# A change to a kernel

A Trainium2 kernel in Tile. Each change is traced through the code before it is run; then its result is given, and at the end why.

## The inputs

From the reference program:

~~~python
kernel_name = 'mk_hybrid_d1_jaxref_r4_5baa11'
~~~

The reference program's inputs, by name, type and shape:

~~~text
L0_attn_a_x: float32 [1, 4096, 256]
L0_attn_a_Wi: float32 [256, 256]
L0_attn_a_bi: float32 [256]
L0_attn_a_Wf: float32 [256, 256]
L0_attn_a_bf: float32 [256]
L0_attn_a_Wo: float32 [256, 256]
L0_attn_a_bo: float32 [256]
L0_attn_a_Ws: float32 [256, 256]
L0_attn_a_bs: float32 [256]
L0_attn_a_gamma: float32 [256]
L0_attn_a_beta: float32 [256]
L0_attn_b_Wq: float32 [256, 256]
L0_attn_b_bq: float32 [256]
L0_attn_b_Wk: float32 [256, 256]
L0_attn_b_bk: float32 [256]
L0_attn_b_Wv: float32 [256, 256]
L0_attn_b_bv: float32 [256]
L0_attn_b_Wo: float32 [256, 256]
L0_attn_b_bo: float32 [256]
L0_ffn_W_r: float32 [256, 256]
L0_ffn_W_k: float32 [256, 256]
L0_ffn_W_v: float32 [256, 256]
L0_ffn_mu_r: float32 [256]
L0_ffn_mu_k: float32 [256]
~~~

## The kernel

This version passes the check below.

~~~python
from contextlib import ExitStack
import numpy as np
import concourse.bass as bass
import concourse.tile as tile
from concourse import mybir
from concourse.masks import make_identity
from concourse._compat import with_exitstack
F32 = mybir.dt.float32
F32R = mybir.dt.float32r
BF16 = mybir.dt.bfloat16
AF = mybir.ActivationFunctionType
ALU = mybir.AluOpType
AX = mybir.AxisListType
PSUM = bass.MemoryType.PSUM
DRAM = bass.MemoryType.DRAM
P = 128
T = 4096
D = 256
NB = 8
QB = 512
HB = 256
HD = 16
NG = 4
EPS = 1e-5
NEG = -3e38
RINGS = 6, 8
SETS = 2, 3
EARLY = 3
PACE = 40, 60, 200
FIRST = [0, 1], [2, 3], [4, 5, 6]
PRESET = 30
LAG = 8
MARGIN = 12
VW = 16 * (HD + 1) + 15
@with_exitstack
def hybrid_kernel(ctx: ExitStack, tc: tile.TileContext, x, w_s4, w_ffn, w_att, cvec, rvec, out):
    nc = tc.nc
    consts = ctx.enter_context(tc.tile_pool(name="consts", bufs=1))
    dram = ctx.enter_context(tc.tile_pool(name="dram", bufs=1, space=DRAM))
    small = ctx.enter_context(tc.tile_pool(name="small", bufs=2))
    att = ctx.enter_context(tc.tile_pool(name="att", bufs=1))
    psum = ctx.enter_context(tc.tile_pool(name="psum", bufs=1, space=PSUM))
    BI, BF, BO, BS, MUR, MUK, BQ, BK = range(8)
    GAM, BET, BV, BOA = range(4)
    WI, WF, WO, WS = range(4)
    WR, WK, WV = range(3)
    AQ, AK, AV, AO = range(4)
    nh = QB // HB * NB
    nj = HB // P
    kd = [dram.tile([8, 2, 48, QB], F32, name=f"kd{b}") for b in range(NB)]
    qd = [dram.tile([8, 2, 48, QB], F32, name=f"qd{b}") for b in range(NB)]
    vd = [dram.tile([P, 4, VW], F32, name=f"vd{b}") for b in range(NB)]
    x2d = [dram.tile([P, nj, D], F32, name=f"x2d{h}") for h in range(nh)]
    od = [dram.tile([P, 4, D], F32, name=f"od{b}") for b in range(NB)]
    turns = {"st": FIRST[0], "mx": FIRST[1], "o": [7], "dense": [5, 6, 0, 3, 1, 4, 2]}
    taken = dict.fromkeys(turns, 0)
    def bank(who, shape, name):
        i = turns[who][taken[who] % len(turns[who])]
        taken[who] += 1
        return psum.tile(shape, F32, tag=f"b{i}", name=name)
    def set_turns(who, banks):
        turns[who], taken[who] = banks, 0
    ident = consts.tile([P, P], F32, name="ident")
    make_identity(nc, ident)
    cv = consts.tile([P, 8, 2], F32, name="cv")
    nc.scalar.dma_start(cv, cvec)
    rv = consts.tile([P, 4, D], F32, name="rv")
    hb = consts.tile([P, 3, 2], F32, name="hb")
    nc.vector.tensor_scalar(hb, cv[:, 0:3, :], 0.5, None, ALU.mult)
    omu = consts.tile([P, 2, 2], F32, name="omu")
    nc.vector.tensor_scalar(omu, cv[:, MUR:MUK + 1, :], -1.0, 1.0, ALU.mult, ALU.add)
    mhalf = consts.tile([P, 4], F32, name="mhalf")
    nc.gpsimd.memset(mhalf, -0.5)
    carry = [consts.tile([P, 2, 1], F32, name=f"carry{i}") for i in range(2)]
    for t in carry:
        nc.gpsimd.memset(t, 0.0)
    ident_bf = consts.tile([P, P], BF16, name="ident_bf")
    nc.vector.tensor_copy(ident_bf, ident)
    mask_bf = consts.tile([P, P], BF16, name="mask_bf")
    nc.gpsimd.memset(mask_bf, 0.0)
    nc.gpsimd.affine_select(mask_bf, mask_bf, [[-1, P]], ALU.is_ge, NEG, base=0, channel_multiplier=1)
    class Dense:
        def __init__(self, work, bufs, who):
            self.work, self.bufs, self.who = work, bufs, who
        def tile(self, shape, tag, name, dtype=F32):
            return self.work.tile(shape, dtype, tag=tag, bufs=self.bufs.get(tag, 1), name=name)
        def parts(self, tag, n):
            return self.tile([P, 2, 2, HB], tag, f"{tag}_{n}", F32R)
        def copy(self, dst, src):
            if state["max"] == len(units) - 1:
                nc.vector.tensor_copy(dst, src)
            else:
                nc.scalar.copy(dst, src)
        def split_weights(self, pool, src, name, eng, raw="u"):
            hi = pool.tile([P, 2, D], F32R, name=f"{name}_hi")
            lo = pool.tile([P, 2, D], F32R, name=f"{name}_lo")
            raw = self.tile([P, 2, D], raw, f"{name}_raw")
            eng.dma_start(raw, src)
            nc.scalar.copy(hi, raw)
            nc.vector.tensor_tensor(lo, raw, hi.bitcast(F32), ALU.subtract)
            return hi, lo
        def normalise(self, dst, src, n):
            mv = small.tile([P, nj, 2], F32, tag=f"mv{n[0]}", name=f"mv_{n}")
            for j in range(nj):
                st = small.tile([P, 6], F32, tag=f"st{n[0]}", name=f"st_{n}_{j}")
                nc.vector.bn_stats(st, src[:, j])
                nc.vector.bn_aggr(mv[:, j], st)
            rs = small.tile([P, nj], F32, tag=f"rs{n[0]}", name=f"rs_{n}")
            nc.gpsimd.tensor_scalar(rs, mv[:, :, 1], EPS, None, ALU.add)
            nc.gpsimd.tensor_tensor(rs, rs, mhalf[:, 0:nj], ALU.pow)
            nm = small.tile([P, nj], F32, tag=f"nm{n[0]}", name=f"nm_{n}")
            nc.vector.scalar_tensor_tensor(nm, mv[:, :, 0], -1.0, rs, ALU.mult, ALU.mult)
            for j in range(nj):
                if state["max"] == len(units) - 1:
                    nc.vector.tensor_scalar(dst[:, j], src[:, j], rs[:, j:j + 1], nm[:, j:j + 1], ALU.mult, ALU.add)
                else:
                    nc.scalar.activation(dst[:, j], src[:, j], AF.Identity, bias=nm[:, j:j + 1], scale=rs[:, j:j + 1])
        def turn(self, src, n):
            ps = bank(self.who, [P, 2, HB], f"tp_{n}")
            for c in range(2):
                for j in range(nj):
                    nc.tensor.transpose(ps[:, c, j * P:(j + 1) * P], src[:, j, c * P:(c + 1) * P], ident)
            return ps
        def split(self, t, src, eng):
            self.copy(t[:, 0], src)
            eng.tensor_tensor(t[:, 1], src, t[:, 0].bitcast(F32), ALU.subtract)
        def turn_split(self, src, tag, n):
            t = self.parts(tag, n)
            self.split(t, self.turn(src, n), nc.vector)
            return t
        def project(self, w, t, n):
            ps = bank(self.who, [P, 2, HB], f"pj_{n}")
            terms = [(a, b, c) for c in range(2) for a, b in ((0, 0), (1, 0), (0, 1))]
            for e in range(2):
                for i, (a, b, c) in enumerate(terms):
                    nc.tensor.matmul(ps[:, e], w[a][:, c, e * P:(e + 1) * P], t[:, b, c], start=(i == 0), stop=(i == 5))
            return ps
        def project_tok(self, t, w, n):
            ps = bank(self.who, [P, nj, D], f"pt_{n}")
            terms = [(a, b, c) for c in range(2) for a, b in ((0, 0), (1, 0), (0, 1))]
            for j in range(nj):
                for k, (a, b, c) in enumerate(terms):
                    nc.tensor.matmul(ps[:, j], t[:, b, c, j * P:(j + 1) * P], w[a][:, c], start=(k == 0), stop=(k == 5))
            return ps
        def ffn(self, dst, src, which, w, n):
            u = self.tile([P, nj, D], "u", f"fu_{n}")
            self.normalise(u, src, f"f{n}")
            ut = self.tile([P, 2, HB + 1], "fut", f"fut_{n}")
            nc.gpsimd.tensor_copy(ut[:, :, 0:1], carry[which])
            self.copy(ut[:, :, 1:HB + 1], self.turn(u, f"f{n}"))
            yield
            nc.gpsimd.tensor_copy(carry[which], ut[:, :, HB:HB + 1])
            mixed = {}
            for m in (1, 0):
                mx = self.tile([P, 2, HB], "mx", f"mx{m}_{n}")
                for c in range(2):
                    if state["max"] == len(units) - 1:
                        nc.vector.tensor_scalar(mx[:, c], ut[:, c, 0:HB], omu[:, m, c:c + 1], None, ALU.mult)
                    else:
                        nc.scalar.activation(mx[:, c], ut[:, c, 0:HB], AF.Copy, scale=omu[:, m, c:c + 1])
                    nc.vector.scalar_tensor_tensor(mx[:, c], ut[:, c, 1:HB + 1], cv[:, MUR + m, c:c + 1], mx[:, c],
                                                   ALU.mult, ALU.add)
                mixed[m] = self.parts(f"mix{m}", n)
                self.split(mixed[m], mx, nc.gpsimd)
            ps = self.project(w[WK], mixed[1], f"k{n}")
            k = self.tile([P, 2, HB], "k", f"k_{n}")
            nc.scalar.activation(k, ps, AF.Relu)
            nc.vector.tensor_tensor(k, k, k, ALU.mult)
            ka = self.parts("ka", n)
            self.split(ka, k, nc.vector)
            yield
            ps = self.project_tok(mixed[0], w[WR], f"r{n}")
            r = self.tile([P, nj, D], "r", f"r_{n}")
            nc.scalar.activation(r, ps, AF.Tanh, scale=0.5)
            yield
            ps = self.project_tok(ka, w[WV], f"v{n}")
            nc.vector.scalar_tensor_tensor(r, r, 1.0, ps, ALU.add, ALU.mult)
            nc.vector.scalar_tensor_tensor(dst, r, 0.5, src, ALU.mult, ALU.add)
    def in_periods(order, n):
        running = {}
        for k in range(n + max(d for _, d in order)):
            for stage, d in order:
                h = k - d
                if 0 <= h < n:
                    if (stage, h) not in running:
                        running[stage, h] = stage(h)
                    while next(running[stage, h], None) is False:
                        yield False
                    yield
    ring, sets = [], []
    def add_tiles(pool, nring, nsets):
        for _ in range(nsets):
            i = add_tiles.sets
            add_tiles.sets += 1
            qs = [pool.tile([P, QB], F32R, name=f"q{i}{h}") for h in range(4)]
            for t in qs:
                nc.gpsimd.memset(t.bitcast(F32), 0.0)
            sets.append(qs)
        for _ in range(nring):
            i = add_tiles.ring
            add_tiles.ring += 1
            kt = pool.tile([P, 2, QB], F32R, name=f"kr{i}")
            nc.gpsimd.memset(kt.bitcast(F32), 1.0)
            ring.append((kt, pool.tile([P, 4, 83], F32, name=f"vr{i}")))
    add_tiles.sets = add_tiles.ring = 0
    mst = [att.tile([P, 4, 32], F32, name=f"mst{i}") for i in range(2)]
    units = [(g, b) for b in range(min(EARLY, NB)) for g in range(NG)]
    units += [(g, b) for g in range(NG) for b in range(EARLY, NB)]
    kv, qset = {}, {}
    pieces = {"n": 0}
    ready = {}
    state = {"searched": 0, "loaded": 0, "max": -1, "main": -1, "credit": 0.0, "fill": 0.0, "ahead": False, "p": 0}
    last_pe = [None]
    later = []
    def in_turn(ins):
        if last_pe[0] is not None:
            tc.add_manual_dep(ins.ins, last_pe[0].ins.name, mybir.DependencyInfo(
                mybir.DependencyClass.NoSync, mybir.DependencyReason.DATA), reason="in_turn")
        last_pe[0] = ins
    def load_ahead():
        while state["loaded"] < len(units):
            g, b = units[state["loaded"]]
            missing = [c for c in range(b + 1) if (g, c) not in kv]
            if b not in ready or len(ring) < len(missing) or not sets:
                return
            for c in missing:
                kt, v = kv[g, c] = ring.pop(0)
                for half in range(2):
                    nc.sync.dma_start(kt[64 * half + 2:64 * half + 50].bitcast(F32),
                                      kd[c][2 * g:2 * g + 2, half].rearrange("a r t -> r a t"))
            qs = qset[g, b] = sets.pop(0)
            for h in range(4):
                r0 = 64 * (h % 2)
                nc.gpsimd.memset(qs[h][r0:r0 + 2].bitcast(F32), 0.0)
                nc.sync.dma_start(qs[h][r0 + 2:r0 + 50].bitcast(F32), qd[b][2 * g + h // 2, h % 2])
            for c in missing:
                nc.sync.dma_start(kv[g, c][1], vd[c][:, :, 68 * g:68 * g + 83])
            state["loaded"] += 1
    def unit_max(g, b):
        n = f"{g}{b}"
        qs = qset[g, b]
        mp = small.tile([P, 16, 8], F32, tag="mp", name=f"mp{n}")
        for h in range(4):
            for j in range(4):
                q = qs[h][:, j * P:(j + 1) * P]
                for c in range(b + 1):
                    ps = bank("mx", [P, QB], f"mx{n}_{h}_{j}_{c}")
                    keys = kv[g, c][0][:, h // 2]
                    w = QB
                    if c < b:
                        in_turn(nc.tensor.matmul(ps, q, keys, start=True, stop=True))
                    else:
                        w = (j + 1) * P
                        w2 = max(w, 256)
                        in_turn(nc.tensor.matmul(ps[:, 0:w2], q, keys[:, 0:w2], start=True, stop=False))
                        in_turn(nc.tensor.matmul(ps[:, w - P:w], ident_bf, mask_bf, start=False, stop=True))
                    nc.vector.tensor_reduce(mp[:, 4 * j + h, c:c + 1], ps[:, 0:w], AX.X, ALU.max)
                    yield
        m = small.tile([P, 4, 4], F32, tag="m", name=f"m{n}")
        nc.vector.tensor_reduce(m.rearrange("p a b -> p (a b)"), mp[:, :, 0:b + 1], AX.X, ALU.max)
        ms = mst[units.index((g, b)) % 2]
        hi = small.tile([P, 4, 4], F32R, tag="mhi", name=f"mhi{n}")
        nc.vector.tensor_scalar(hi, m, -1.0, None, ALU.mult)
        nc.vector.tensor_copy(ms[:, :, 0:8:2], hi.bitcast(F32))
        nc.vector.scalar_tensor_tensor(ms[:, :, 1:8:2], m, -1.0, hi.bitcast(F32), ALU.mult, ALU.subtract)
        def finish():
            pt = bank("mx", [P, QB], f"mt{n}")
            for j in range(4):
                in_turn(nc.tensor.transpose(pt[0:32, j * P:(j + 1) * P], ms[:, j], ident))
            mr = small.tile([8, QB], F32R, tag="mr", bufs=1, name=f"mr{n}")
            nc.scalar.copy(mr, pt[0:8])
            for h in range(4):
                r0 = 64 * (h % 2)
                nc.sync.dma_start(qs[h][r0:r0 + 2].bitcast(F32), mr[2 * h:2 * h + 2].bitcast(F32))
        later.append([6, (g, b), finish])
    def all_max():
        for i, (g, b) in enumerate(units):
            while state["loaded"] <= i or (not state["ahead"] and pieces["n"] < ready[b] + LAG):
                yield False
            for _ in unit_max(g, b):
                yield True
            state["max"] = i
    stream = all_max()
    def search(n):
        for _ in range(n):
            more = next(stream, False)
            state["searched"] += more
            if not more:
                return False
        return True
    def pass_time(upto=None):
        for item in list(later):
            item[0] -= 1
            if item[0] <= 0 or item[1] == upto:
                later.remove(item)
                item[2]()
    fillers = []
    front_pools, back_pools = ExitStack(), ExitStack()
    late = {}
    def widen():
        if not late:
            front_pools.close()
            late["more"] = back_pools.enter_context(tc.tile_pool(name="more", bufs=1, reuse_waits="tile"))
            late["back"] = back_pools.enter_context(tc.tile_pool(name="back", bufs=1, reuse_waits="tile"))
            add_tiles(late["more"], RINGS[1], SETS[1])
            state["ahead"] = True
            load_ahead()
    def fill(n):
        for _ in range(n):
            while fillers:
                try:
                    if next(fillers[0]) is not False:
                        pieces["n"] += 1
                    break
                except StopIteration:
                    fillers.pop(0)
            if not fillers:
                if len(turns["mx"]) < 4:
                    set_turns("mx", [3, 4, 5, 6])
                    set_turns("st", [0, 1, 2])
                    widen()
                return
            load_ahead()
    weights = [(att, f"p{i}") for i in range(3)]
    def unit_main(i, search_rate, fill_rate):
        g, b = units[i]
        n = f"{g}{b}"
        qs = qset[g, b]
        o = bank("o", [P, QB], f"o{n}")
        nk = 4 * b + 4
        pend = []
        batch = len(weights) // 2
        def values(i, kb, kj, q0, p):
            for h in range(4):
                in_turn(nc.tensor.matmul(o[32 * h:32 * h + 32, q0:], kv[g, kb][1][:, kj, 17 * h:17 * h + 32],
                                         p[:, h, q0:], start=(i == 0), stop=(i == nk - 1), tile_position=(0, 32 * h)))
        order = list(range(4 * b, nk)) + list(range(4 * b))
        for i, kt in enumerate(order):
            kb, kj = divmod(kt, 4)
            q0 = kj * P if kb == b else 0
            s0 = min(q0, 256)
            pool, tag = weights[state["p"] % len(weights)]
            state["p"] += 1
            p = pool.tile([P, 4, QB], F32, tag=tag, name=f"p{n}_{kt}")
            for h in range(4):
                st = bank("st", [P, QB], f"s{n}_{kt}_{h}")
                in_turn(nc.tensor.matmul(st[:, s0:], kv[g, kb][0][:, h // 2, kj * P:(kj + 1) * P], qs[h][:, s0:],
                                         start=True, stop=True))
                state["credit"] += search_rate(4 * i + h)
                k = int(state["credit"])
                state["credit"] -= k
                search(k)
                state["fill"] += fill_rate(4 * i + h)
                k = int(state["fill"])
                state["fill"] -= k
                fill(k)
                pass_time()
                nc.scalar.activation(p[:, h, q0:], st[:, q0:], AF.Exp, scale=0.25)
            if kb == b:
                nc.gpsimd.affine_select(p[:, :, q0:q0 + P], p[:, :, q0:q0 + P], [[0, 4], [1, P]], ALU.is_ge, 0.0,
                                        base=0, channel_multiplier=-1)
            pend.append((i, kb, kj, q0, p))
            if len(pend) >= 2 * batch:
                for args in pend[:batch]:
                    values(*args)
                del pend[:batch]
        for args in pend:
            values(*args)
        ot = att.tile([P, QB], F32, tag="ot", name=f"ot{n}")
        nc.scalar.copy(ot, o)
        def finish():
            pt = bank("mx", [P, 4, P], f"ott{n}")
            for j in range(4):
                in_turn(nc.tensor.transpose(pt[:, j], ot[:, j * P:(j + 1) * P], ident))
            ptv = pt.rearrange("p j (h w) -> p j h w", w=32)
            rc = small.tile([P, 4, 4], F32, tag="rc", name=f"rc{n}")
            nc.vector.reciprocal(rc, ptv[:, :, :, 16])
            if g == NG - 1 and b in whole:
                oa = whole[b][:, :, 64 * g:64 * g + 64]
            else:
                oa = att.tile([P, 4, 64], F32, tag="oa", bufs=2, name=f"oa{n}")
            nc.vector.tensor_tensor(oa.rearrange("p j (h w) -> p j h w", w=16), ptv[:, :, :, 0:16],
                                    rc.unsqueeze(3).to_broadcast([P, 4, 4, 16]), ALU.mult)
            if b not in whole:
                nc.sync.dma_start(od[b][:, :, 64 * g:64 * g + 64], oa)
            done[b] = done.get(b, 0) + 1
        later.append([6, ("o", g, b), finish])
        sets.append(qset.pop((g, b)))
        if b < EARLY or b == NB - 1:
            ring.extend(kv.pop((g, c)) for c in range(b + 1))
        load_ahead()
    whole = {}
    done = {}
    fr = front_pools.enter_context(tc.tile_pool(name="front", bufs=1, reuse_waits="tile"))
    de = Dense(fr, {"x": 4, "hl": 2, "u": 2, "su": 3, "ut": 2, "y": 2, "x1": 2, "x2": 2, "fut": 2}, "dense")
    ws4, wffn, watt = {}, {}, {}
    xs = {}
    def load_x(h):
        if h < nh:
            xs[h] = de.tile([P, nj, D], "x", f"x_{h}")
            nc.sync.dma_start(xs[h], x[h * HB:(h + 1) * HB].rearrange("(j p) d -> p j d", p=P))
    load_x(0)
    for i, nm, eng, raw in ((WS, "ws", nc.sync, "u"), (WI, "wi", nc.scalar, "u"), (WF, "wf", nc.sync, "x1"),
                            (WO, "wo", nc.scalar, "x1")):
        ws4[i] = de.split_weights(fr, w_s4[:, i], nm, eng, raw)
    nc.scalar.dma_start(rv, rvec.partition_broadcast(P))
    for h in (1, 2):
        load_x(h)
    for i, nm, raw in ((WK, "wk", "x2"), (WR, "wr", "x2"), (WV, "wv", "u")):
        wffn[i] = de.split_weights(consts, w_ffn[:, i], nm, nc.sync, raw)
    for i, nm, raw in ((AQ, "aq", "u"), (AK, "ak", "x2"), (AV, "av", "x2")):
        watt[i] = de.split_weights(fr, w_att[:, i], nm, nc.sync, raw)
    vstage = fr.tile([P, nj, VW], F32, name="vstage")
    nc.gpsimd.memset(vstage, 1.0)
    hlast = [None]
    x1s, x2s = {}, {}
    us, uts, ys = {}, {}, {}
    def enter(h):
        u = us[h] = de.tile([P, nj, D], "su", f"u_{h}")
        de.normalise(u, xs[h], f"a{h}")
        nc.gpsimd.tensor_tensor(xs[h], xs[h], rv[:, BET:BET + 1].to_broadcast([P, nj, D]), ALU.add)
        uts[h] = de.turn_split(u, "ut", f"a{h}")
        load_x(h + 3)
        yield
    def recur(h):
        ut = uts.pop(h)
        g = {}
        for i in (WS, WI, WF, WO):
            ps = de.project(ws4[i], ut, f"g{h}_{i}")
            g[i] = de.tile([P, 2, HB], "y" if i == WO else f"g{i}", f"g{i}_{h}")
            for e in range(2):
                if i == WS:
                    nc.scalar.activation(g[i][:, e], ps[:, e], AF.Tanh, bias=cv[:, BS, e:e + 1])
                else:
                    nc.scalar.activation(g[i][:, e], ps[:, e], AF.Tanh, bias=hb[:, i, e:e + 1], scale=0.5)
            if i == WI:
                nc.vector.scalar_tensor_tensor(g[WS], g[WI], 1.0, g[WS], ALU.add, ALU.mult)
            if i == WF:
                nc.gpsimd.tensor_scalar(g[WF], g[WF], 0.5, 0.5, ALU.mult, ALU.add)
                hs = de.tile([P, 2, HB], "h", f"h{h}")
                for e in range(2):
                    nc.vector.tensor_tensor_scan(hs[:, e], g[WF][:, e], g[WS][:, e],
                                                 0.0 if h == 0 else hlast[0][:, e], ALU.mult, ALU.add)
                hlast[0] = small.tile([P, 2, 1], F32, tag="hl", name=f"hl{h}")
                nc.gpsimd.tensor_copy(hlast[0], hs[:, :, HB - 1:HB])
            if i == WO:
                ys[h] = g[WO]
                nc.vector.scalar_tensor_tensor(ys[h], g[WO], 1.0, hs, ALU.add, ALU.mult)
            yield
    def leave(h):
        xt, u, y = xs.pop(h), us.pop(h), ys.pop(h)
        ps = bank("dense", [P, nj, D], f"zp_{h}")
        for j in range(nj):
            for c in range(2):
                nc.tensor.transpose(ps[:, j, c * P:(c + 1) * P], y[:, c, j * P:(j + 1) * P], ident)
        nc.vector.scalar_tensor_tensor(u, ps, 0.25, u, ALU.mult, ALU.add)
        de.normalise(u, u, f"z{h}")
        nc.gpsimd.tensor_tensor(u, u, rv[:, GAM:GAM + 1].to_broadcast([P, nj, D]), ALU.mult)
        x1s[h] = de.tile([P, nj, D], "x1", f"x1_{h}")
        nc.gpsimd.tensor_tensor(x1s[h], u, xt, ALU.add)
        yield
    def first_ffn(h):
        x2s[h] = de.tile([P, nj, D], "x2", f"x2_{h}")
        yield from de.ffn(x2s[h], x1s.pop(h), 0, wffn, f"1{h}")
        nc.sync.dma_start(x2d[h], x2s[h])
    def qkv(h):
        b, t0 = h // 2, HB * (h % 2)
        u = de.tile([P, nj, D], "u", f"u3_{h}")
        de.normalise(u, x2s.pop(h), f"c{h}")
        ut = de.turn_split(u, "u3t", f"c{h}")
        yield
        for w, bias, dst, isk in ((AK, BK, kd[b], True), (AQ, BQ, qd[b], False)):
            ps = de.project(watt[w], ut, f"qk{h}_{w}")
            for e in range(2):
                hl = de.tile([P, 2, HB], "hl", f"hl{h}_{e}_{w}", F32R)
                hi, lo = hl[:, 0], hl[:, 1]
                nc.scalar.activation(hi, ps[:, e], AF.Identity, bias=cv[:, bias, e:e + 1])
                nc.vector.scalar_tensor_tensor(lo, ps[:, e], cv[:, bias, e:e + 1], hi.bitcast(F32), ALU.add, ALU.subtract)
                for k, t in enumerate((hi, lo, hi) if isk else (hi, hi, lo)):
                    nc.sync.dma_start(
                        dst[4 * e:4 * e + 4, :, 16 * k:16 * k + 16, t0:t0 + HB].rearrange("a h r t -> (a h) r t"),
                        t.bitcast(F32))
            yield
        ps = de.project_tok(ut, watt[AV], f"v{h}")
        nc.vector.tensor_tensor(
            vstage[:, :, 0:272].rearrange("p j (h w) -> p j h w", w=17)[:, :, :, 0:16],
            ps.rearrange("p j (h w) -> p j h w", w=16),
            rv[:, BV].rearrange("p (h w) -> p h w", w=16).unsqueeze(1).to_broadcast([P, nj, 16, 16]), ALU.add)
        nc.sync.dma_start(vd[b][:, nj * (h % 2):nj * (h % 2) + nj], vstage)
        if h % 2:
            ready[b] = pieces["n"]
        yield
    E, R, L, F, Q = enter, recur, leave, first_ffn, qkv
    fillers.append(in_periods([(R, 1), (F, 3), (Q, 4), (R, 1), (F, 3), (Q, 4), (R, 1), (F, 2), (Q, 4), (R, 1),
                               (E, 0), (Q, 4), (L, 1), (F, 2)], nh))
    fill(PRESET)
    for t in mst:
        nc.gpsimd.memset(t, 0.0)
    add_tiles(att, RINGS[0], SETS[0])
    while 0 not in ready:
        fill(1)
    fill(LAG)
    load_ahead()
    set_turns("dense", FIRST[2])
    def back(bk):
        wo = bk.split_weights(late["back"], w_att[:, AO], "ao", nc.sync)
        x3s = {}
        def project_out(h):
            b, j0 = h // 2, nj * (h % 2)
            while done.get(b) != NG:
                yield False
            if b not in whole:
                whole[b] = bk.tile([P, 4, D], "oa", f"boa{b}")
                nc.sync.dma_start(whole[b], od[b])
            oa = whole[b][:, j0:j0 + nj]
            x3 = x3s[h] = bk.tile([P, nj, D], "x", f"x3{h}")
            nc.sync.dma_start(x3, x2d[h])
            oat = bk.turn_split(oa, "oat", f"o{h}")
            nc.gpsimd.tensor_tensor(x3, x3, rv[:, BOA:BOA + 1].to_broadcast([P, nj, D]), ALU.add)
            yield
            ps = bk.project_tok(oat, wo, f"ao{h}")
            nc.vector.tensor_tensor(x3, ps, x3, ALU.add)
            yield
        def second_ffn(h):
            x3 = x3s.pop(h)
            yield from bk.ffn(x3, x3, 1, wffn, f"2{h}")
            nc.sync.dma_start(out[h * HB:(h + 1) * HB].rearrange("(j p) d -> p j d", p=P), x3)
        O, F = project_out, second_ffn
        return in_periods([(F, 1), (O, 0), (F, 1), (O, 0), (F, 1), (F, 0)], nh)
    for i, (g, b) in enumerate(units):
        while state["max"] < i:
            if not search(1):
                fill(1)
            pass_time()
        pass_time((g, b))
        ns = 16 * (b + 1)
        if i == NG * EARLY - 1:
            fill(10 ** 6)
            widen()
        need = sum(16 * (c + 1) for _, c in units[:i + 2]) - state["searched"]
        rate = max((need + MARGIN) / ns, 1.0 if b >= EARLY else 0.0)
        if i == NG * EARLY:
            bk = Dense(late["back"], {"x": 2, "oa": 2}, "dense")
            fillers.append(back(bk))
        if b >= EARLY:
            busy = g == NG - 1 or g == 0 and b < EARLY + 2
            set_turns("mx", [3, 4, 5] if busy else [3, 4, 5, 6])
            set_turns("dense", [6] if busy else [])
        if b >= EARLY and g == NG - 1:
            whole[b] = bk.tile([P, 4, D], "oa", f"boa{b}")
            nc.sync.dma_start(whole[b][:, :, 0:64 * g], od[b][:, :, 0:64 * g])
        if i == len(units) - 1:
            set_turns("dense", [6, 3, 4, 5])
        if b < EARLY:
            unit_main(i, lambda k: rate, lambda k: PACE[b] / ns / NG)
        else:
            unit_main(i, lambda k: rate, lambda k: (18 if g == 0 else 14) / ns if busy else 0.0)
        state["main"] = i
    for item in list(later):
        item[2]()
    set_turns("dense", [6, 3, 4, 5, 0, 1, 2])
    while fillers:
        fill(1)
    back_pools.close()
def kernel(**inputs):
    import concourse.bacc as bacc
    from concourse.bass_utils import run_bass_kernel_spmd
    a = {k: np.asarray(v) for k, v in inputs.items()}
    def mat(w):
        return w.reshape(2, P, D).transpose(1, 0, 2)
    arrays = {
        "x": a["L0_attn_a_x"].reshape(T, D),
        "w_s4": np.stack([mat(a["L0_attn_a_" + n]) for n in ("Wi", "Wf", "Wo", "Ws")], 1),
        "w_ffn": np.stack([mat(a["L0_ffn_" + n].T) for n in ("W_r", "W_k", "W_v")], 1),
        "w_att": np.stack([mat(a["L0_attn_b_" + n].T) for n in ("Wq", "Wk", "Wv", "Wo")], 1),
        "cvec": np.stack([a[n].reshape(2, P).T for n in (
            "L0_attn_a_bi", "L0_attn_a_bf", "L0_attn_a_bo", "L0_attn_a_bs", "L0_ffn_mu_r", "L0_ffn_mu_k",
            "L0_attn_b_bq", "L0_attn_b_bk")], 1),
        "rvec": np.stack([a[n] for n in ("L0_attn_a_gamma", "L0_attn_a_beta", "L0_attn_b_bv", "L0_attn_b_bo")], 0),
    }
    nc = bacc.Bacc("TRN2", target_bir_lowering=False, num_devices=1)
    feed, args = {}, []
    for n, v in arrays.items():
        v = np.ascontiguousarray(v)
        feed[f"in_{n}_dram"] = v
        args.append(nc.dram_tensor(f"in_{n}_dram", v.shape, mybir.dt.from_np(v.dtype), kind="ExternalInput").ap())
    args.append(nc.dram_tensor("out_0_dram", (T, D), F32, kind="ExternalOutput").ap())
    with tile.TileContext(nc) as tc:
        hybrid_kernel(tc, *args)
    r = run_bass_kernel_spmd(nc, [feed], core_ids=[0])
    return r.results[0]["out_0_dram"].reshape(1, T, D)
~~~

## The check

Each version is built for the chip and then run in the instruction-level simulator with its race detector on. The run must end, and the outputs must be finite and agree with the reference within bounds. A version can fail by a data race, a semaphore race, a deadlock, NaN or inf, wrong values, a read of memory that it has not written, or a refusal by the build. The simulator fills memory that was never written with NaN and refuses most reads of bytes that still belong to an earlier tile. Tile gives a tile its slot at its first write; tiles of one tag take their slots in the order in which the code first writes them, while other ready work may be reordered; a deadlock over slots is found when the kernel is built. The race detector takes semaphore waits and drains, with what follows from them, as order. Queue order serves between TensorE's matmuls and transposes, except in the row-tile case below; on another engine it does not order a compute instruction's write after an earlier compute instruction's read, whatever the distance. It also counts as data races, when nothing orders them, two engines on one PSUM bank and 32-partition quadrant, reads included; two matmuls from different row tiles of one tiling mode into one bank and quadrant; and two Pool instructions in which different Q7 cores both read or both write the same 16 partitions, the cores being counted from each operand's start partition. A wait on an engine's compute instruction covers its earlier compute instructions. Most reads of SBUF or PSUM bytes last written under another tensor's name are refused, padding included.

## Change 1, to the kernel above

~~~diff
--- before.py
+++ after.py
@@ -28,6 +28,8 @@
 EARLY = 3
 PACE = 40, 60, 200
 FIRST = [0, 1], [2, 3], [4, 5, 6]
+FIRSTN = 5
+SECN = 13
 PRESET = 30
 LAG = 8
 MARGIN = 12
@@ -79,6 +81,10 @@
     mask_bf = consts.tile([P, P], BF16, name="mask_bf")
     nc.gpsimd.memset(mask_bf, 0.0)
     nc.gpsimd.affine_select(mask_bf, mask_bf, [[-1, P]], ALU.is_ge, NEG, base=0, channel_multiplier=1)
+    splits, firsts = [], []
+    def after(ins, first):
+        tc.add_manual_dep(ins.ins, first.ins.name, mybir.DependencyInfo(
+            mybir.DependencyClass.NoSync, mybir.DependencyReason.DATA), reason="after")
     class Dense:
         def __init__(self, work, bufs, who):
             self.work, self.bufs, self.who = work, bufs, who
@@ -87,7 +93,7 @@
         def parts(self, tag, n):
             return self.tile([P, 2, 2, HB], tag, f"{tag}_{n}", F32R)
         def copy(self, dst, src):
-            if state["max"] == len(units) - 1:
+            if light_on_dve():
                 nc.vector.tensor_copy(dst, src)
             else:
                 nc.scalar.copy(dst, src)
@@ -96,25 +102,34 @@
             lo = pool.tile([P, 2, D], F32R, name=f"{name}_lo")
             raw = self.tile([P, 2, D], raw, f"{name}_raw")
             eng.dma_start(raw, src)
-            nc.scalar.copy(hi, raw)
-            nc.vector.tensor_tensor(lo, raw, hi.bitcast(F32), ALU.subtract)
+            def split():
+                ins = nc.scalar.copy(hi, raw)
+                if name != "ws":
+                    after(ins, firsts[-1])
+                after(nc.vector.tensor_tensor(lo, raw, hi.bitcast(F32), ALU.subtract), firsts[-3])
+            splits.append(split)
             return hi, lo
         def normalise(self, dst, src, n):
             mv = small.tile([P, nj, 2], F32, tag=f"mv{n[0]}", name=f"mv_{n}")
             for j in range(nj):
                 st = small.tile([P, 6], F32, tag=f"st{n[0]}", name=f"st_{n}_{j}")
-                nc.vector.bn_stats(st, src[:, j])
+                ins = nc.vector.bn_stats(st, src[:, j])
+                if n != "a0":
+                    after(ins, firsts[0])
                 nc.vector.bn_aggr(mv[:, j], st)
             rs = small.tile([P, nj], F32, tag=f"rs{n[0]}", name=f"rs_{n}")
-            nc.gpsimd.tensor_scalar(rs, mv[:, :, 1], EPS, None, ALU.add)
+            nc.vector.tensor_scalar(rs, mv[:, :, 1], EPS, None, ALU.add)
             nc.gpsimd.tensor_tensor(rs, rs, mhalf[:, 0:nj], ALU.pow)
             nm = small.tile([P, nj], F32, tag=f"nm{n[0]}", name=f"nm_{n}")
-            nc.vector.scalar_tensor_tensor(nm, mv[:, :, 0], -1.0, rs, ALU.mult, ALU.mult)
+            ins = nc.vector.scalar_tensor_tensor(nm, mv[:, :, 0], -1.0, rs, ALU.mult, ALU.mult)
+            firsts.append(ins)
             for j in range(nj):
-                if state["max"] == len(units) - 1:
+                if light_on_dve():
                     nc.vector.tensor_scalar(dst[:, j], src[:, j], rs[:, j:j + 1], nm[:, j:j + 1], ALU.mult, ALU.add)
                 else:
-                    nc.scalar.activation(dst[:, j], src[:, j], AF.Identity, bias=nm[:, j:j + 1], scale=rs[:, j:j + 1])
+                    ins = nc.scalar.activation(dst[:, j], src[:, j], AF.Identity, bias=nm[:, j:j + 1],
+                                               scale=rs[:, j:j + 1])
+                    firsts.append(ins)
         def turn(self, src, n):
             ps = bank(self.who, [P, 2, HB], f"tp_{n}")
             for c in range(2):
@@ -123,6 +138,8 @@
             return ps
         def split(self, t, src, eng):
             self.copy(t[:, 0], src)
+            if state["main"] == len(units) - 1:
+                eng = nc.vector
             eng.tensor_tensor(t[:, 1], src, t[:, 0].bitcast(F32), ALU.subtract)
         def turn_split(self, src, tag, n):
             t = self.parts(tag, n)
@@ -154,7 +171,7 @@
             for m in (1, 0):
                 mx = self.tile([P, 2, HB], "mx", f"mx{m}_{n}")
                 for c in range(2):
-                    if state["max"] == len(units) - 1:
+                    if light_on_dve():
                         nc.vector.tensor_scalar(mx[:, c], ut[:, c, 0:HB], omu[:, m, c:c + 1], None, ALU.mult)
                     else:
                         nc.scalar.activation(mx[:, c], ut[:, c, 0:HB], AF.Copy, scale=omu[:, m, c:c + 1])
@@ -176,6 +193,8 @@
             ps = self.project_tok(ka, w[WV], f"v{n}")
             nc.vector.scalar_tensor_tensor(r, r, 1.0, ps, ALU.add, ALU.mult)
             nc.vector.scalar_tensor_tensor(dst, r, 0.5, src, ALU.mult, ALU.add)
+    def light_on_dve():
+        return state["max"] == len(units) - 1 and state["main"] < len(units) - 1
     def in_periods(order, n):
         running = {}
         for k in range(n + max(d for _, d in order)):
@@ -406,12 +425,11 @@
     nc.scalar.dma_start(rv, rvec.partition_broadcast(P))
     for h in (1, 2):
         load_x(h)
-    for i, nm, raw in ((WK, "wk", "x2"), (WR, "wr", "x2"), (WV, "wv", "u")):
-        wffn[i] = de.split_weights(consts, w_ffn[:, i], nm, nc.sync, raw)
-    for i, nm, raw in ((AQ, "aq", "u"), (AK, "ak", "x2"), (AV, "av", "x2")):
-        watt[i] = de.split_weights(fr, w_att[:, i], nm, nc.sync, raw)
     vstage = fr.tile([P, nj, VW], F32, name="vstage")
     nc.gpsimd.memset(vstage, 1.0)
+    def split_weights():
+        while splits:
+            splits.pop(0)()
     hlast = [None]
     x1s, x2s = {}, {}
     us, uts, ys = {}, {}, {}
@@ -493,7 +511,17 @@
     E, R, L, F, Q = enter, recur, leave, first_ffn, qkv
     fillers.append(in_periods([(R, 1), (F, 3), (Q, 4), (R, 1), (F, 3), (Q, 4), (R, 1), (F, 2), (Q, 4), (R, 1),
                                (E, 0), (Q, 4), (L, 1), (F, 2)], nh))
-    fill(PRESET)
+    fill(1)
+    split_weights()
+    fill(FIRSTN)
+    for i, nm, raw in ((WK, "wk", "x2"), (WR, "wr", "x2"), (WV, "wv", "u")):
+        wffn[i] = de.split_weights(consts, w_ffn[:, i], nm, nc.sync, raw)
+    split_weights()
+    fill(SECN)
+    for i, nm, raw in ((AQ, "aq", "u"), (AK, "ak", "x2"), (AV, "av", "x2")):
+        watt[i] = de.split_weights(fr, w_att[:, i], nm, nc.sync, raw)
+    split_weights()
+    fill(PRESET - 1 - FIRSTN - SECN)
     for t in mst:
         nc.gpsimd.memset(t, 0.0)
     add_tiles(att, RINGS[0], SETS[0])
@@ -504,7 +532,12 @@
     set_turns("dense", FIRST[2])
     def back(bk):
         wo = bk.split_weights(late["back"], w_att[:, AO], "ao", nc.sync)
+        split_weights()
         x3s = {}
+        def load_x2(h):
+            x3s[h] = bk.tile([P, 4, D], "oa", f"x3{h}")[:, 0:nj] if h == nh - 1 else bk.tile([P, nj, D], "x", f"x3{h}")
+            nc.sync.dma_start(x3s[h], x2d[h])
+            return x3s[h]
         def project_out(h):
             b, j0 = h // 2, nj * (h % 2)
             while done.get(b) != NG:
@@ -513,8 +546,7 @@
                 whole[b] = bk.tile([P, 4, D], "oa", f"boa{b}")
                 nc.sync.dma_start(whole[b], od[b])
             oa = whole[b][:, j0:j0 + nj]
-            x3 = x3s[h] = bk.tile([P, nj, D], "x", f"x3{h}")
-            nc.sync.dma_start(x3, x2d[h])
+            x3 = x3s[h] if h in x3s else load_x2(h)
             oat = bk.turn_split(oa, "oat", f"o{h}")
             nc.gpsimd.tensor_tensor(x3, x3, rv[:, BOA:BOA + 1].to_broadcast([P, nj, D]), ALU.add)
             yield
@@ -543,18 +575,20 @@
             bk = Dense(late["back"], {"x": 2, "oa": 2}, "dense")
             fillers.append(back(bk))
         if b >= EARLY:
-            busy = g == NG - 1 or g == 0 and b < EARLY + 2
+            busy = g == NG - 1
             set_turns("mx", [3, 4, 5] if busy else [3, 4, 5, 6])
             set_turns("dense", [6] if busy else [])
         if b >= EARLY and g == NG - 1:
             whole[b] = bk.tile([P, 4, D], "oa", f"boa{b}")
             nc.sync.dma_start(whole[b][:, :, 0:64 * g], od[b][:, :, 0:64 * g])
         if i == len(units) - 1:
-            set_turns("dense", [6, 3, 4, 5])
+            set_turns("dense", [6, 4, 5])
+            set_turns("mx", [4, 5])
+            set_turns("st", [0, 1, 2, 3])
         if b < EARLY:
             unit_main(i, lambda k: rate, lambda k: PACE[b] / ns / NG)
         else:
-            unit_main(i, lambda k: rate, lambda k: (18 if g == 0 else 14) / ns if busy else 0.0)
+            unit_main(i, lambda k: rate, lambda k: (18 if g == 0 else 20) / ns if busy else 0.0)
         state["main"] = i
     for item in list(later):
         item[2]()
~~~

### Trace

1. The diff, in order.
 - `FIRSTN`, `SECN`: counts of filler pieces.
 - `splits`, `firsts`, `after`: NoSync edges.
 - `copy`, `normalise`, `ffn`: the test becomes `light_on_dve()`.
 - `split_weights`: hi/lo work is deferred; raw tiles use tags `u`, `x1`, `x2`.
 - `normalise`: the `rs` add moves to VectorE, and edges are added.
 - `split`: VectorE after the last unit.
 - Weight loads for `wffn`, `watt` move between `fill` calls.
 - `back`: `split_weights()`, `load_x2`; the last x3 uses tag `oa`.
 - Main loop: `busy` becomes `g == NG - 1` only; `mx`, `st`, `dense` banks change in the last unit; the rate 14 becomes 20.

2. Do the `firsts` indices exist, and on the right engine? `fill(1)` runs k=0: only `(E, 0)` has a legal h, so `enter(0)` appends nm (VectorE) and two activations (ScalarE). `firsts[-1]` is a ScalarE activation and `firsts[-3]` the VectorE nm; each edge joins instructions of one engine and points backwards in the code. `a0` itself has no edge on `firsts[0]`. At the `ao` split `state["max"]` is not the last unit, so the last three entries keep that pattern. Closed.

3. Are the raw tiles safe? The `u` order is ws, wi, wv, fu_0, aq, fu_1, u3_0. `fill(5)` runs R(0) four times and E(1). `fill(13)` runs L(0); R(1) three times, F(0), R(1), E(2), L(1), F(0); then R(2), F(0), R(2), F(0), so x2_0 is written there. The `x2` order becomes wk, wr, x2_0, ak, av, x2_1 over 2 slots. av waits for wk's successor x2_0 to be released by the normalise in Q(0), which is later in the code. That normalise needs u3_0, whose slot comes from aq or fu_1; neither needs av. `hi`/`lo` of av are first needed by the last piece of Q(0). No cycle. `ws` to `wo` are split before R(0), and `wffn` before F(0). Closed.

4. `nc.vector.tensor_scalar(rs, mv[:, :, 1], EPS, ...)` works on SBUF only, and the Pool `pow` that follows depends on it through tile `rs`; Tile inserts the wait. In `split` with VectorE, one input is at most from PSUM and the other from SBUF, which is legal. Closed.

5. The `busy` change. It decides when `back` pieces run, and so the order in which tag `oa` (bufs 2) is first written. Does the new order still fit two slots? `back` is added at i=12. For i=12 to 26, g is 0, 1 or 2, so `busy` is False and the fill rate is 0.0. The only other call is `fill(1)` when `search(1)` fails. The rate is at least 1.0, and `need` reaches units[:i+2], so the search stays ahead. Loading has 14 ring tiles: eight for g=0 leave six, enough for (1,3), which needs 4. Nothing there forces back pieces. Before the change, g=0 with b=3 and 4 gave 18 pieces each, 36 in all.

6. Pieces in `back`: k=0 gives O(0), O(0), F(0), which is 3. Every later k gives six: F(k-1), O(k), F(k-1), O(k), F(k-1), F(k). With 36 pieces, k=0 to 5 (33) were complete, so boa0, boa1 and boa2 had been loaded and read by O(0) to O(5) before boa3 was written. Now none has been.

7. i=27, unit (3,3): the line `whole[b] = bk.tile([P, 4, D], "oa", f"boa{b}")` and its DMA write boa3 first, taking one slot. Then `unit_main` calls `fill_rate` 64 times at 20/64, so about 20 pieces: 3 + 6 + 6 + 5. That reaches O(3). boa0 takes the other slot and is read by O(0) and O(1); boa1 follows it after its release and is read by O(2) and O(3). boa3 is still live, for O(6) and O(7).

8. i=28, unit (3,4): before its fills, `nc.sync.dma_start(whole[b][:, :, 0:64 * g], ...)` writes boa4, which takes the slot boa1 leaves. Both slots now hold boa3 and boa4. The 20 pieces of this unit begin with F(3), F(3), and then O(4), piece 23. There `b = 2` is not in `whole`, so boa2 is made in tag `oa` and `nc.sync.dma_start(whole[b], od[b])` is its first write. The write order is boa3, boa0, boa1, boa4, boa2.

9. Can boa3 or boa4 be released before boa2 gets a slot? boa3 is released after the transposes of O(6) and O(7); boa4 after O(8) and O(9). O(4)'s transposes write `tp_o4`, and with `set_turns("dense", [6])` the tile is in tag b6, which has one slot. `tp_o6` uses b6 too and is first written after `tp_o4` in the code. `oat`, with one buffer, has the same order. So O(6) waits for `tp_o4`, `tp_o4` waits for boa2, and boa2 waits for O(6) and O(7). Reordering other ready work does not help, as both tags keep code order. A shift of one piece does not help either: O(4)'s first piece is number 23 and only about 20 fit in unit 27.

10. The rest, briefly. x315 in tag `oa` is `[P, 4, D]` cut to two rows, and it comes last. In the last unit `st` takes bank 3, while `mx` is 4, 5 and `dense` 6, 4, 5; tags serialise shared banks. These places show no fault.

11. Forecast: the cycle of step 9 is over slots and holds on every schedule, so the build should find it before any value or race is seen. The weight-splitting half looks sound; the fault lies in the removed g=0 fills, which used to drain boa0 to boa2.

Verdict before the run: it deadlocks (chance of passing: 4 in 100).

### Result

The version deadlocked.

~~~text
DeadlockException: Deadlock detected!
Tile boa2_21630 (needed by I-21631, InstDMACopy from kernel.py::547) is waiting for a slot of tag 'oa' of pool 'back' (bufs=2); all of that tag's slots are held by boa3_20592, boa4_21478.
Tile x35_21927 (needed by I-21928, InstDMACopy from kernel.py::539) is waiting for a slot of tag 'x' of pool 'back' (bufs=2); all of that tag's slots are held by x33_21345, x34_21632.
Tile mx37_1_0_3_23670 (needed by I-23671, InstMatmult from kernel.py::270) is waiting for a slot of tag 'b5' of pool 'psum' (bufs=1); all of that tag's slots are held by ott35_23636.
If the tiles on a line above must be live at the same time, raise bufs= for their tag or give some of them another tag.
  line 622, in kernel: with tile.TileContext(nc) as tc:
~~~

## Trying a fix

Steps 5 to 9 found it: `boa2_21630` from line 547 waits on `boa3_20592` and `boa4_21478`. The `x35_21927` and `mx37_1_0_3_23670` lines queue behind it. The repair must drain boa0 to boa2 before unit 27; restoring the `busy` line alone does so without extra slots.

~~~diff
--- before.py
+++ after.py
@@ -576,5 +576,5 @@
             fillers.append(back(bk))
         if b >= EARLY:
-            busy = g == NG - 1
+            busy = g == NG - 1 or g == 0 and b < EARLY + 2
             set_turns("mx", [3, 4, 5] if busy else [3, 4, 5, 6])
             set_turns("dense", [6] if busy else [])
~~~

Units 12 and 13 offer 36 pieces; 34 run, O(6) then blocking on done[3], so O(0) to O(5) precede boa3. Each later unit needs 12 of its 20 pieces, so boa5, boa6 and boa7 find released slots, and x315 follows boa6. No SBUF is added. The remaining risk is a race or slot cycle hidden in the new last-unit banks or the VectorE split, which the failed build never reached in simulation. Chance of passing: 87 in 100.

The patched version passed the check.

The check passes, so the build found a slot order and no hidden race showed; the patched version was not run on a chip. The patch cures the fault by taking back one part of the change: in units (0,3) and (0,4) `busy` is true again and `dense` takes bank 6 from `mx`. The rest of the change stays. "Must drain boa0 to boa2 before unit 27" overstates: boa2 only has to be written before boa4, so more fills in unit 27 are another place, untested. "Each later unit needs 12 of its 20 pieces" holds for units 28 to 31 only: in unit 27 no piece runs, since O(6) still waits for `done[3]`, which is complete only once unit (3,3) has finished.

## Why change 1 failed

Rule, from the code and the message: of two slots, given in write order, at least one must free without the waiting tile. In the starting kernel `g == 0 and b < EARLY + 2` protected these lines: it asked for 18 pieces in each of two units, which put boa2's last read, in O(5), ahead of boa3's write.

On a chip. The build stops while the instructions are being ordered, so no program exists and nothing reaches a chip.

The trace in hindsight. The forecast was right and so was its cause. Steps 7 to 9 decided it; the piece counts and the write order recount correctly.

Step 3 is false in "av waits for wk's successor x2_0 to be released": tag `x2` has two slots, so av takes whichever of x2_0 and ak is released first, and ak needs only its own split. Its "No cycle" stands.

Step 5's "Nothing there forces back pieces" was partly estimated; the message, with boa4 ahead of boa2, leaves room for at most about two pieces before the 20 of unit (3,3). Its "36 in all", used again in step 6, counts requests: piece 35, O(6), yields False until `done[3]` is complete, so 34 pieces ran. That k=0 to 5 were complete still holds. Step 6's "Every later k gives six" fails at k=16, which gives only the three pieces of F(15); the fault does not turn on it. The trace named no second fault, and the patched version showed none.

To carry over. When a change moves or thins out interleaved filler work, recount which tiles of each shared tag are written first, and check that the last uses of at least one slot holder do not depend on the tile that is waiting, whether through data or through the slots of another tag or bank.
